# A change to a kernel

A Trainium2 kernel in Tile for eight cores. Each change is traced through the code before it is run; then its result is given, and at the end why.

## The reference

~~~python
import numpy as np
import jax
import jax.numpy as jnp
def _softmax(x, axis=-1):
    return jax.nn.softmax(x, axis=axis)
def _gelu(x):
    return jax.nn.gelu(x, approximate=True)
def _silu(x):
    return jax.nn.silu(x)
def _sigmoid(x):
    return jax.nn.sigmoid(x)
def _layernorm(x, axis=-1, eps=1e-05):
    m = jnp.mean(x, axis=axis, keepdims=True)
    v = jnp.var(x, axis=axis, keepdims=True)
    return (x - m) / jnp.sqrt(v + eps)
def _scatter_add(tgt, idx, src, axis=0):
    return tgt.at[idx].add(src)
def _segment_sum(src, seg, n):
    return jax.ops.segment_sum(src, seg, n)
kernel_name = 'mk_prb_d1_jaxref_r4_4d471f'
def setup_float32(seed: int=0):
    np.random.seed(seed)
    _w = jnp.asarray
    def _L0_attn_setup():
        import jax, jax.numpy as jnp
        import numpy as np
        B, T, D, N, R = (2, 512, 256, 16, 64)
        key = jax.random.key(0)
        ks = jax.random.split(key, 8)
        sc = 0.02
        return {'x': jax.random.normal(ks[0], (B, T, D), jnp.float32), 'W_in': jax.random.normal(ks[1], (2 * D, D), jnp.float32) * sc, 'conv_w': jax.random.normal(ks[2], (D, 3), jnp.float32) * sc, 'W_x': jax.random.normal(ks[3], (R + 2 * N, D), jnp.float32) * sc, 'W_dt': jax.random.normal(ks[4], (D, R), jnp.float32) * sc, 'b_dt': jnp.ones((D,), jnp.float32), 'A_log': jnp.full((D, N), -2.0, jnp.float32), 'D_param': jnp.ones((D,), jnp.float32), 'W_C': jax.random.normal(ks[5], (D, N), jnp.float32) * sc, 'W_out': jax.random.normal(ks[6], (D, D), jnp.float32) * sc}
    _L0_attn_in = _L0_attn_setup()
    def _L0_ffn_setup():
        import jax, jax.numpy as jnp
        import numpy as np
        B, C, D = (2, 512, 256)
        I = 512
        E, K = (8, 2)
        CF = 1.25
        key = jax.random.key(0)
        k1, k2, k3, k4 = jax.random.split(key, 4)
        scale = 0.02
        return {'hidden_states': jax.random.normal(k1, (B, C, D), jnp.float32), 'Wg': jax.random.normal(k2, (E, D), jnp.float32) * scale, 'W1': jax.random.normal(k3, (E, D, 2 * I), jnp.float32) * scale, 'W2': jax.random.normal(k4, (E, I, D), jnp.float32) * scale}
    _L0_ffn_in = _L0_ffn_setup()
    _d = {'L0_attn_x': _L0_attn_in['x'], 'L0_attn_W_in': _L0_attn_in['W_in'], 'L0_attn_conv_w': _L0_attn_in['conv_w'], 'L0_attn_W_x': _L0_attn_in['W_x'], 'L0_attn_W_dt': _L0_attn_in['W_dt'], 'L0_attn_b_dt': _L0_attn_in['b_dt'], 'L0_attn_A_log': _L0_attn_in['A_log'], 'L0_attn_D_param': _L0_attn_in['D_param'], 'L0_attn_W_C': _L0_attn_in['W_C'], 'L0_attn_W_out': _L0_attn_in['W_out'], 'L0_ffn_Wg': _L0_ffn_in['Wg'], 'L0_ffn_W1': _L0_ffn_in['W1'], 'L0_ffn_W2': _L0_ffn_in['W2']}
    _x0 = _d['L0_attn_x']
    _d['L0_attn_x'] = jax.random.normal(jax.random.fold_in(jax.random.key(0), 1), (1, 4096, 256), dtype=_x0.dtype)
    del _x0
    return _d
def reference_float32(L0_attn_x, L0_attn_W_in, L0_attn_conv_w, L0_attn_W_x, L0_attn_W_dt, L0_attn_b_dt, L0_attn_A_log, L0_attn_D_param, L0_attn_W_C, L0_attn_W_out, L0_ffn_Wg, L0_ffn_W1, L0_ffn_W2):
    def _L0_attn_ref(x, W_in, conv_w, W_x, W_dt, b_dt, A_log, D_param, W_C, W_out):
        import jax, jax.numpy as jnp
        import numpy as np
        B, T, D, N, R = (2, 512, 256, 16, 64)
        xz = jnp.einsum('btd,ed->bte', x, W_in)
        xc, z = jnp.split(xz, 2, axis=-1)
        xp = jnp.pad(xc, ((0, 0), (1, 1), (0, 0)))
        xconv = xp[:, :-2] * conv_w[:, 0] + xp[:, 1:-1] * conv_w[:, 1] + xp[:, 2:] * conv_w[:, 2]
        xs = jax.nn.silu(xconv)
        x_dbl = jnp.einsum('btd,ed->bte', xs, W_x)
        dt_param = x_dbl[..., :R]
        Bp = x_dbl[..., R:R + N]
        Cp = x_dbl[..., R + N:]
        dt = jax.nn.softplus(dt_param @ W_dt.T + b_dt) + 1e-05
        A_disc = jnp.exp(-jnp.exp(A_log)[None, None] * dt[..., None])
        Bx = Bp[:, :, None, :] * dt[..., None] * xs[..., None]
        C = Cp @ W_C.T
        def step(s, inp):
            A_t, Bx_t = inp
            s = A_t * s + Bx_t
            return (s, s.sum(-1))
        s0 = jnp.zeros((x.shape[0], D, N), x.dtype)
        _, ssum = jax.lax.scan(step, s0, (A_disc.transpose(1, 0, 2, 3), Bx.transpose(1, 0, 2, 3)))
        ssum = ssum.transpose(1, 0, 2)
        y = C * ssum + D_param * xs
        return jnp.einsum('btd,ed->bte', y, W_out) * jax.nn.silu(z)
    def _L0_ffn_ref(hidden_states, Wg, W1, W2):
        import jax, jax.numpy as jnp
        import numpy as np
        B, C, D = (2, 512, 256)
        I = 512
        E, K = (8, 2)
        CF = 1.25
        Bx, Cx, d = hidden_states.shape
        N = Bx * Cx
        cap = int(N * K * CF / E)
        x = hidden_states.reshape(N, d)
        logits = x @ Wg.T
        top_v, top_i = jax.lax.top_k(logits, K)
        gates = jax.nn.softmax(top_v, axis=-1)
        flat_e = top_i.reshape(N * K)
        gates_f = gates.reshape(N * K)
        tok = jnp.repeat(jnp.arange(N), K)
        onehot = jax.nn.one_hot(flat_e, E, dtype=jnp.int32)
        pos = jnp.cumsum(onehot, axis=0) - 1
        pos_f = jnp.take_along_axis(pos, flat_e[:, None], axis=1)[:, 0]
        keep = pos_f < cap
        pos_safe = jnp.where(keep, pos_f, cap)
        exp_batches = jnp.zeros((E, cap, d), x.dtype).at[flat_e, pos_safe].set(x[tok], mode='drop')
        h = jnp.einsum('ecd,edf->ecf', exp_batches, W1)
        inp, gate = jnp.split(h, 2, axis=-1)
        h = jax.nn.gelu(inp, approximate=False) * gate
        exp_out = jnp.einsum('eci,eid->ecd', h, W2)
        gathered = exp_out[flat_e, jnp.minimum(pos_safe, cap - 1)]
        contrib = jnp.where(keep, gates_f, 0.0)[:, None] * gathered
        out = jax.ops.segment_sum(contrib, tok, num_segments=N)
        return out.reshape(Bx, Cx, d)
    x = L0_attn_x
    xn = _layernorm(x, axis=-1)
    x = x + _L0_attn_ref(xn, L0_attn_W_in, L0_attn_conv_w, L0_attn_W_x, L0_attn_W_dt, L0_attn_b_dt, L0_attn_A_log, L0_attn_D_param, L0_attn_W_C, L0_attn_W_out) + _L0_ffn_ref(xn, L0_ffn_Wg, L0_ffn_W1, L0_ffn_W2)
    return x
_drawn_inputs = setup_float32
def setup_float32(seed=0):
    import zlib
    import numpy as np
    out = dict(_drawn_inputs(seed))
    spreads = {'L0_attn_b_dt': (1.0, 0.6), 'L0_attn_A_log': (-2.0, 0.6), 'L0_attn_D_param': (1.0, 0.6)}
    factors = {'L0_attn_W_in': 8.0,
     'L0_attn_conv_w': 8.0,
     'L0_attn_W_x': 8.0,
     'L0_attn_W_C': 8.0,
     'L0_attn_W_out': 8.0,
     'L0_ffn_Wg': 29.056,
     'L0_ffn_W1': 25.376,
     'L0_ffn_W2': 25.32}
    for name, (base, spread) in spreads.items():
        noise = np.random.default_rng([zlib.crc32(name.encode()), seed]).standard_normal(out[name].shape)
        drawn = base * np.exp(spread * noise) if base else spread * noise
        out[name] = jnp.asarray(drawn.astype(out[name].dtype))
    for name, factor in factors.items():
        out[name] = (out[name] * factor).astype(out[name].dtype)
    return out
def setup_inputs():
    return {k: jnp.asarray(v).astype(jnp.bfloat16) for k, v in setup_float32(0).items()}
def reference(**inputs):
    out = reference_float32(**{k: v.astype(jnp.float32) for k, v in inputs.items()})
    return jax.tree.map(lambda v: v.astype(jnp.bfloat16), out)
~~~

## The kernel

This version passes the check below.

~~~python
import math
from contextlib import ExitStack
import numpy as np
import ml_dtypes
import concourse.bass as bass
import concourse.tile as tile
from concourse import mybir
from concourse.expressions import smax, smin
AF = mybir.ActivationFunctionType
ALU = mybir.AluOpType
AX = mybir.AxisListType
BF = mybir.dt.bfloat16
F32 = mybir.dt.float32
G8 = [list(range(8))]
T, D, E, CAP = 4096, 256, 8, 1280
NK = 4
CHK = T // NK
LN_EPS = 1e-5
DT_EPS = 1e-5
UNITS = [(0, e) for e in range(E)] + [(1, e) for e in (3, 4, 5, 6, 7, 0, 1, 2)]
def input_shard_spec():
    return {}
def _tables(nc):
    bf = ml_dtypes.bfloat16
    ident = np.eye(128, dtype=np.float32)
    upper = np.triu(np.ones((128, 128), np.float32), 1)
    sel = np.zeros((128, 2, 32), np.float32)
    for p in range(128):
        for h in range(2):
            sel[p, h, h * 16 + p // 8] = 1.0
    cst = np.concatenate([ident, upper, sel.reshape(128, 64)], axis=1)
    percore = np.zeros((8, 8, 2), np.float32)
    for c in range(8):
        for p in range(8):
            side, k = divmod(p, 4)
            gone = (side == 0 and k == 0 and c == 0) or (side == 1 and k == 3 and c == 7)
            percore[c, p, 0] = 0.0 if gone else 1.0
            percore[c, p, 1] = 1.0 if p < c else 0.0
    return (nc.inline_tensor(cst.astype(bf), name="cst_tab"),
            nc.inline_tensor(percore, name="percore_tab"))
def kernel(tc, ins, outs):
    nc = tc.nc
    out = outs[0]
    x = ins["L0_attn_x"]
    cst_d, pc_d = _tables(nc)
    V, S, PE, PL = nc.vector, nc.scalar, nc.tensor, nc.gpsimd
    groups = [(0, 1), (1, 4)]
    du_d = [nc.dram_tensor(f"du_d{i}", [16, 4, b - a, 8, 128], BF) for i, (a, b) in enumerate(groups)]
    g_d = nc.dram_tensor("g_d", [8, NK, 128], BF)
    b_d = [nc.dram_tensor(f"b_d{i}", [16, b - a, 8, 128], BF) for i, (a, b) in enumerate(groups)]
    pid = nc.sync.partition_id()
    with ExitStack() as st:
        st.enter_context(tc.manual_schedule())
        cp = st.enter_context(tc.tile_pool(name="const", bufs=1))
        wk = st.enter_context(tc.tile_pool(name="work", bufs=2))
        ps = st.enter_context(tc.tile_pool(name="ps", bufs=2, space=bass.MemoryType.PSUM))
        ph = st.enter_context(tc.tile_pool(name="ph", bufs=1, space=bass.MemoryType.PSUM))
        pacc = st.enter_context(tc.tile_pool(name="pacc", bufs=1, space=bass.MemoryType.PSUM))
        def pst(shape, dt, name):
            return ps.tile(shape, dt, name=name, tag="ps")
        ab = [0]
        def pht(shape, dt, name):
            ab[0] ^= 1
            return ph.tile(shape, dt, name=name, tag=f"ph{ab[0]}")
        warm = cp.tile([128, 512], BF, name="warm")
        V.memset(warm[:], 0.0)
        S.preload_act_table_set("natural_log_exp_and_others")
        x2 = x[0]
        xt = cp.tile([128, NK, D], BF, name="xt")
        xr = x2.rearrange("(k r) d -> r k d", k=NK)
        nc.sync.dma_start(xt[:], xr[bass.ds(pid * 128, 128)])
        win = cp.tile([128, 4, D], BF, name="win")
        S.dma_start(win[:], ins["L0_attn_W_in"][:, :].rearrange("(a p) d -> p a d", p=128))
        cst = cp.tile([128, 320], BF, name="cst")
        PL.dma_start(cst[:], cst_d[:, :])
        ident = cst[:, 0:128]
        upper = cst[:, 128:256]
        sel = cst[:, 256:320].rearrange("p (h m) -> p h m", h=2)
        cw = cp.tile([128, 2, 3], BF, name="cw")
        S.dma_start(cw[:], ins["L0_attn_conv_w"][:, :].rearrange("(a p) d -> p a d", p=128))
        hal = cp.tile([8, D], BF, name="hal")
        pc = cp.tile([8, 2], F32, name="pc")
        nc.sync.dma_start(pc[:], pc_d[bass.ds(pid, 1)].rearrange("o p c -> (o p) c"))
        nc.sync.dma_start(hal[0:1], x2[bass.ds(smax(pid * 128 - 1, 0), 1)])
        nc.sync.dma_start(hal[1:4], x2[bass.ds(pid * 128 + CHK - 1, 2 * CHK + 1)][0:2 * CHK + 1:CHK])
        nc.sync.dma_start(hal[4:7], x2[bass.ds(pid * 128 + 128, 2 * CHK + 1)][0:2 * CHK + 1:CHK])
        nc.sync.dma_start(hal[7:8], x2[bass.ds(smin(pid * 128 + 128 + 3 * CHK, T - 1), 1)])
        wx = cp.tile([96, D], BF, name="wx")
        S.dma_start(wx[:], ins["L0_attn_W_x"][:, :])
        wg = cp.tile([8, D], BF, name="wg")
        nc.sync.dma_start(wg[:], ins["L0_ffn_Wg"][:, :])
        wdt = cp.tile([128, 2, 64], BF, name="wdt")
        PL.dma_start(wdt[:], ins["L0_attn_W_dt"][:, :].rearrange("(a p) d -> p a d", p=128))
        bdt = cp.tile([1, D], BF, name="bdt")
        PL.dma_start(bdt[:], ins["L0_attn_b_dt"][:][None])
        wc = cp.tile([128, 2, 128], BF, name="wc")
        PL.memset(wc[:], 0.0)
        PL.dma_start(wc[:, :, 96:112], ins["L0_attn_W_C"][:, :].rearrange("(a p) d -> p a d", p=128))
        alog = cp.tile([128, 2, 2], BF, name="alog")
        for h in range(2):
            for nh in range(2):
                nc.sync.dma_start(alog[:, h, nh:nh + 1],
                                  ins["L0_attn_A_log"][bass.ds(pid * 16 + h * 128, 16), nh * 8:nh * 8 + 8][:, :, None])
        dpr = cp.tile([128, 2], BF, name="dpr")
        PL.dma_start(dpr[:], ins["L0_attn_D_param"][:].rearrange("(a p) -> p a", p=128))
        wout = cp.tile([128, 2, D], BF, name="wout")
        PL.dma_start(wout[:], ins["L0_attn_W_out"][:, :].rearrange("(a p) d -> p a d", p=128))
        w1, w2 = {}, {}
        def load_expert(e, eng=nc.sync, part=None):
            if part != 1:
                w1[e] = wk.tile([128, 2, 1024], BF, name="w1", bufs=5)
                w2[e] = wk.tile([128, 4, D], BF, name="w2", bufs=5)
            if part != 1:
                eng.dma_start(w1[e][:], ins["L0_ffn_W1"][e].rearrange("(k p) f -> p k f", p=128))
            if part != 0:
                eng.dma_start(w2[e][:], ins["L0_ffn_W2"][e].rearrange("(k p) f -> p k f", p=128))
        load_expert(0)
        load_expert(1)
        ones = cp.tile([128, 512], BF, name="ones")
        PL.memset(ones[:], 1.0)
        cbias = cp.tile([128, 1], F32, name="cbias")
        V.memset(cbias[:], LN_EPS)
        mv = cp.tile([128, NK + 1, 2], F32, name="mv")
        V.memset(mv[:, 0], 1.0)
        wxT = cp.tile([128, 2, 112], BF, name="wxT")
        V.memset(wxT[:], 0.0)
        cwf = cp.tile([128, 2, 3], F32, name="cwf")
        V.tensor_copy(cwf[:], cw[:])
        dg = cp.tile([128, 2, 3, 128], BF, name="dg")
        for a in range(2):
            for j in range(3):
                V.tensor_scalar(dg[:, a, j], ident, cwf[:, a, j:j + 1], None, op0=ALU.mult)
        def transposes(src_views):
            pt = pst([128, 8, 128], BF, "pt")
            for q, v in enumerate(src_views):
                PE.transpose(pt[:, q], v, ident)
            return pt
        def spin(n):
            dum = pst([128, 512], F32, "dum")
            for _ in range(n):
                PE.matmul(dum[:], warm[:, 0:128], warm[:], start=True, stop=True)
        spin(8)
        wcT = cp.tile([128, 2, 2, 3, 128], BF, name="wcT")
        pws = []
        for dk in range(2):
            pw = pht([128, 2, 512], F32, "pw")
            for a in range(2):
                PE.matmul(pw[:, a, 0:384], win[:, a, dk * 128:dk * 128 + 128], dg[:, a].rearrange("p j e -> p (j e)"), start=True, stop=True)
            pws.append(pw)
        S.copy(wcT[:, 0].rearrange("p a j e -> p a (j e)"), pws[0][:, :, 0:384])
        wdT = cp.tile([64, 2, 128], BF, name="wdT")
        wgT = cp.tile([128, 2, 8], BF, name="wgT")
        stt = cp.tile([128, NK + 1, 6], F32, name="stt")
        lnv = cp.tile([128, NK + 1], F32, name="lnv")
        rstd = cp.tile([128, NK + 1], F32, name="rstd")
        xn = cp.tile([128, NK, D], BF, name="xn")
        hn = cp.tile([8, D], BF, name="hn")
        xnT = cp.tile([128, 2, NK, 132], BF, name="xnT")
        def stats(k):
            V.bn_stats(stt[:, k + 1], xt[:, k])
            V.bn_aggr(mv[:, k + 1], stt[:, k + 1])
        def norm(k):
            V.tensor_scalar(xn[:, k], xt[:, k], mv[:, k + 1, 0:1], rstd[:, k + 1:k + 2], op0=ALU.subtract, op1=ALU.mult)
        def rs(q0, q1):
            S.activation(lnv[:, q0:q1], mv[:, q0:q1, 1], AF.Ln, bias=cbias[:])
            S.activation(rstd[:, q0:q1], lnv[:, q0:q1], AF.Exp, scale=-0.5)
        xs = cp.tile([128, 2, 512], BF, name="xs")
        xd = cp.tile([112, 512], BF, name="xd")
        du = [cp.tile([128, 4, b - a, 128], BF, name=f"du{i}") for i, (a, b) in enumerate(groups)]
        xT = cp.tile([128, NK, 2, 128], BF, name="xT")
        wzT = cp.tile([128, 2, 2, 128], BF, name="wzT")
        woT = cp.tile([128, 2, 2, 128], BF, name="woT")
        wcpT = cp.tile([128, 2, 128], BF, name="wcpT")
        sz = cp.tile([128, NK, D], BF, name="sz")
        class Coll:
            def __init__(self, stream, outs_):
                self.ctx = tc.collective(replica_groups=G8, shared_outs=outs_, sems=1, stream=stream)
                self.cc = self.ctx.__enter__()
                self.outs, self.n = outs_, 0
            def send(self, o, i, **kw):
                self.n += self.cc.remote_dma_broadcast_einops(o, i, remote_sem=self.cc.sems[0], **kw)
            def done(self):
                self.cc.wait_inc(self.cc.sems[0], self.n, acquire=self.outs)
                self.ctx.__exit__(None, None, None)
        def conv(g, part=None, pcv=None):
            k0, k1 = groups[g]
            w = (k1 - k0) * 128
            if pcv is None:
                pcv = pht([128, 2, 512], F32, "pcv")
            for a in (range(2) if part is None else (part,)):
                i = 0
                for j in range(3):
                    for dk in range(2):
                        PE.matmul(pcv[:, a, 0:w], wcT[:, dk, a, j], xnT[:, dk, k0:k1, 1 + j:129 + j], start=(i == 0), stop=(i == 5))
                        i += 1
            if part != 0:
                S.activation(xs[:, :, k0 * 128:k1 * 128], pcv[:, :, 0:w], AF.Silu)
            return pcv
        pds = {}
        def xdbl(g):
            k0, k1 = groups[g]
            cs, w = slice(k0 * 128, k1 * 128), (k1 - k0) * 128
            pxd = pst([112, 512], F32, "pxd")
            for a in range(2):
                PE.matmul(pxd[:, 0:w], wxT[:, a], xs[:, a, cs], start=(a == 0), stop=(a == 1))
            V.tensor_copy(xd[:, cs], pxd[:, 0:w])
            pd = pht([128, 2, 512], F32, "pd")
            for a in range(2):
                PE.matmul(pd[:, a, 0:w], bdt[:, a * 128:a * 128 + 128], ones[0:1, 0:w], start=True, stop=False)
                PE.matmul(pd[:, a, 0:w], wdT[:, a], xd[0:64, cs], start=False, stop=True)
            pds[g] = pd
        def dtu(g, part):
            k0, k1 = groups[g]
            cs, w = slice(k0 * 128, k1 * 128), (k1 - k0) * 128
            duf = du[g][:].rearrange("p q k t -> p q (k t)")
            if part == 0:
                pds[g] = (pds[g], wk.tile([128, 2, 384], F32, name="sp", bufs=1))
                S.activation(pds[g][1][:, :, 0:w], pds[g][0][:, :, 0:w], AF.Softplus)
                return
            sp = pds[g][1]
            V.tensor_scalar(duf[:, 0:2], sp[:, :, 0:w], DT_EPS, None, op0=ALU.add)
            V.tensor_tensor(duf[:, 2:4], duf[:, 0:2], xs[:, :, cs], op=ALU.mult)
        def fw(g, cc):
            k0, k1 = groups[g]
            cc.send(b_d[g][:], xd[64:80, k0 * 128:k1 * 128].rearrange("p (k t) -> p k t", k=k1 - k0), repeat="R n k t -> S n k R t")
            cc.send(du_d[g][:], du[g][:], rearrange="R (S a) q k t -> S a q k R t")
            cc.done()
        ld = {}
        def big(name):
            return wk.tile([128, 2, CHK], BF, name=name)
        def c_load(k):
            g = 0 if k < 1 else 1
            kk = k - groups[g][0]
            dtb, ub, bb = big("dtb"), big("ub"), big("bb")
            for nh in range(2):
                nc.sync.dma_start(dtb[:, nh], du_d[g][:, nh, kk].rearrange("a r t -> a (r t)")[:, None].to_broadcast([16, 8, CHK]))
                nc.sync.dma_start(bb[:, nh], b_d[g][nh * 8:nh * 8 + 8, kk].rearrange("n r t -> n (r t)")[None].to_broadcast([16, 8, CHK]))
                nc.sync.dma_start(ub[:, nh], du_d[g][:, 2 + nh, kk].rearrange("a r t -> a (r t)")[:, None].to_broadcast([16, 8, CHK]))
            ld[k] = (dtb, ub, bb)
        stats(0)
        early = pacc.tile([128, 8, 128], BF, name="early", tag="b1")
        for k in range(NK):
            for dk in range(2):
                PE.transpose(early[:, 2 * k + dk], xt[:, k, dk * 128:dk * 128 + 128], ident)
        pw_ = pst([128, 8, 128], BF, "pw_")
        for a in range(2):
            PE.transpose(pw_[:, a, 0:96], wx[:, a * 128:a * 128 + 128], ident[0:96, 0:96])
            PE.transpose(pw_[0:64, 2 + a], wdt[:, a], ident)
        late = pacc.tile([128, 8, 128], BF, name="late", tag="b0")
        for dk in range(2):
            for a in range(2):
                PE.transpose(late[:, 2 * dk + a], win[:, 2 + a, dk * 128:dk * 128 + 128], ident)
                PE.transpose(late[:, 4 + 2 * dk + a], wout[:, a, dk * 128:dk * 128 + 128], ident)
        spin(5)
        stats(1)
        stats(2)
        V.tensor_scalar(hal[:], hal[:], pc[:, 0:1], None, op0=ALU.mult)
        V.bn_stats(stt[0:8, 0], hal[:])
        V.bn_aggr(mv[0:8, 0], stt[0:8, 0])
        rs(0, 2)
        S.copy(wcT[:, 1].rearrange("p a j e -> p a (j e)"), pws[1][:, :, 0:384])
        stats(3)
        rs(2, 5)
        S.copy(wxT[:, :, 0:80], pw_[:, 0:2, 0:80])
        S.copy(wxT[:, :, 96:112], pw_[:, 0:2, 80:96])
        S.copy(wdT[:], pw_[0:64, 2:4])
        S.preload_act_table_set("silu_and_others")
        norm(0)
        V.tensor_scalar(hn[:], hal[:], mv[0:8, 0, 0:1], rstd[0:8, 0:1], op0=ALU.subtract, op1=ALU.mult)
        pxn = pht([128, 8, 128], BF, "pxn")
        for dk in range(2):
            PE.transpose(pxn[:, dk], xn[:, 0, dk * 128:dk * 128 + 128], ident)
            PE.transpose(pxn[:, 2 + dk, 0:8], hn[:, dk * 128:dk * 128 + 128], ident[0:8, 0:8])
        spin(2)
        V.tensor_copy(xnT[:, :, 0, 2:130], pxn[:, 0:2])
        V.tensor_copy(xnT[:, :, :, 1], pxn[:, 2:4, 0:4])
        V.tensor_copy(xnT[:, :, :, 130], pxn[:, 2:4, 4:8])
        cfw = Coll("fw", [du_d[0][:], b_d[0][:]])
        for k in range(1, NK):
            norm(k)
        V.tensor_copy(wzT[:].rearrange("p a b d -> p (a b) d"), late[:, 0:4])
        V.tensor_copy(woT[:].rearrange("p a b d -> p (a b) d"), late[:, 4:8])
        conv(0)
        pt = transposes([xn[:, k, dk * 128:dk * 128 + 128] for dk in range(2) for k in range(1, NK)])
        spin(2)
        S.preload_act_table_set("softplus")
        xdbl(0)
        V.tensor_copy(xnT[:, :, 1:NK, 2:130], pt[:, 0:6].rearrange("p (a k) t -> p a k t", a=2))
        V.tensor_copy(xT[:].rearrange("p k a t -> p (k a) t"), early[:])
        dtu(0, 0)
        S.preload_act_table_set("silu_and_others")
        dtu(0, 1)
        fw(0, cfw)
        c_load(0)
        pw_ = pst([128, 4, 128], BF, "pw_")
        for a in range(2):
            PE.transpose(pw_[:, a, 0:8], wg[:, a * 128:a * 128 + 128], ident[0:8, 0:8])
            PE.transpose(pw_[:, 2 + a], wc[:, a], ident)
        V.tensor_copy(wgT[:], pw_[:, 0:2, 0:8])
        V.tensor_copy(wcpT[:], pw_[:, 2:4])
        pcv = conv(1, 0)
        lps = pst([128, NK + 1, 8], F32, "lps")
        for k in range(NK):
            for dk in range(2):
                PE.matmul(lps[:, k], xT[:, k, dk], wgT[:, dk], start=(dk == 0), stop=(dk == 1))
        for dk in range(2):
            PE.matmul(lps[:, NK], ones[:, 0:128], wgT[:, dk], start=(dk == 0), stop=(dk == 1))
        conv(1, 1, pcv)
        sw = cp.tile([128, 8], F32, name="sw")
        lg = cp.tile([128, NK, 8], F32, name="lg")
        tmp = cp.tile([128, NK, 8], F32, name="tmp")
        sh = [128, NK, 8]
        V.tensor_copy(sw[:], lps[:, NK])
        V.tensor_tensor(tmp[:], sw[:, None, :].to_broadcast(sh), mv[:, 1:NK + 1, 0:1].to_broadcast(sh), op=ALU.mult)
        V.tensor_tensor(lg[:], lps[:, 0:NK], tmp[:], op=ALU.subtract)
        V.tensor_tensor(lg[:], lg[:], rstd[:, 1:NK + 1, None].to_broadcast(sh), op=ALU.mult)
        top = cp.tile([128, NK, 8], F32, name="top")
        for k in range(NK):
            V.max(top[:, k], lg[:, k])
        mask = cp.tile([128, NK, 8], BF, name="mask")
        V.tensor_tensor(mask[:], lg[:], top[:, :, 1:2].to_broadcast(sh), op=ALU.is_ge)
        cps = pst([1, 32], F32, "cps")
        PE.matmul(cps[:], ones[:, 0:1], mask[:].rearrange("p k e -> p (k e)"), start=True, stop=True)
        ex = cp.tile([128, NK, 8], F32, name="ex")
        V.tensor_tensor(ex[:], lg[:], top[:, :, 0:1].to_broadcast(sh), op=ALU.subtract)
        V.tensor_tensor(tmp[:, :, 0], top[:, :, 1], top[:, :, 0], op=ALU.subtract)
        V.scalar_tensor_tensor(ex[:], ex[:], 2.0, tmp[:, :, 0:1].to_broadcast(sh), op0=ALU.mult, op1=ALU.subtract)
        S.activation(ex[:], ex[:], AF.Tanh, scale=0.5)
        cnt = cp.tile([1, 32], BF, name="cnt")
        V.tensor_copy(cnt[:], cps[:])
        cnts = cp.tile([8, NK, 8], BF, name="cnts")
        cc = Coll("cnt", [cnts[:]])
        cc.send(cnts[:].rearrange("r k e -> r (k e)"), cnt[:], repeat="R p f -> S (R p) f")
        cc.done()
        load_expert(2, PL)
        load_expert(3, PL)
        for q in range(2):
            pz = pst([128, 2, 256], F32, "pz") if q else pht([128, 2, 256], F32, "pz")
            for k in range(2):
                for dk in range(2):
                    PE.matmul(pz[:, k], xnT[:, dk, 2 * q + k, 2:130], wzT[:, dk].rearrange("p a e -> p (a e)"), start=(dk == 0), stop=(dk == 1))
            S.activation(sz[:, 2 * q:2 * q + 2], pz[:], AF.Silu)
        S.preload_act_table_set("softplus")
        cfw = Coll("fw", [du_d[1][:], b_d[1][:]])
        xdbl(1)
        dtu(1, 0)
        S.preload_act_table_set("exp_and_others")
        sc = cp.tile([128, 2, 2], F32, name="sc")
        S.activation(sc[:], alog[:], AF.Exp)
        S.mul(sc[:], sc[:], -1.0)
        dpf = cp.tile([128, 2], F32, name="dpf")
        V.tensor_copy(dpf[:], dpr[:])
        cm = cp.tile([128, 2, 512], BF, name="cm")
        dxs = cp.tile([128, 2, 512], BF, name="dxs")
        for a in range(2):
            V.tensor_scalar(dxs[:, a], xs[:, a], dpf[:, a:a + 1], None, op0=ALU.mult)
        acc = cp.tile([8, NK, 8], F32, name="acc")
        preb = cp.tile([8, NK, 8], BF, name="preb")
        acf = cp.tile([8, NK, 8], BF, name="acf")
        acl = cp.tile([8, NK, 8], BF, name="acl")
        keep = cp.tile([128, NK, 8], F32, name="keep")
        gt = cp.tile([128, NK, 8], BF, name="gt")
        gT = cp.tile([8, NK, 128], BF, name="gT")
        gb = [cp.tile([128, 8, 256], BF, name=f"gb{q}") for q in range(2)]
        esel = cp.tile([8, 2, 128], BF, name="esel")
        gp = {}
        def gate_a():
            V.tensor_scalar(ex[:], ex[:], 0.5, 0.5, op0=ALU.mult, op1=ALU.add)
            V.tensor_tensor(ex[:], ex[:], mask[:], op=ALU.mult)
            V.memset(acc[:, 0], 0.0)
            for k in range(1, NK):
                V.tensor_tensor(acc[:, k], acc[:, k - 1], cnts[:, k - 1], op=ALU.add)
            V.tensor_scalar(preb[:], cnts[:], pc[:, 1:2], None, op0=ALU.mult)
            V.tensor_copy(acf[:], acc[:])
            V.tensor_tensor(acl[:], acc[:], acf[:], op=ALU.subtract)
            pps = pst([128, 32], F32, "pps")
            PE.matmul(pps[:], upper, mask[:].rearrange("p k e -> p (k e)"), start=True, stop=False)
            for i, t_ in enumerate((preb, acf, acl)):
                PE.matmul(pps[:], ones[0:8, 0:128], t_[:].rearrange("p k e -> p (k e)"), start=False, stop=(i == 2))
            gp["pps"] = pps
            V.tensor_copy(esel[:], ident[0:8, 0:2, None].to_broadcast([8, 2, 128]))
        def gate_b():
            V.tensor_scalar(keep[:].rearrange("p k e -> p (k e)"), gp["pps"][:], float(CAP), None, op0=ALU.is_lt)
            V.tensor_tensor(gt[:], ex[:], keep[:], op=ALU.mult)
            gps = pst([8, NK, 128], BF, "gps")
            for k in range(NK):
                PE.transpose(gps[:, k], gt[:, k], ident)
            gp["gps"] = gps
        def gb_load(q):
            nc.sync.dma_start(gb[q][:], g_d[:, 2 * q:2 * q + 2].rearrange("e k t -> e (k t)")[None].to_broadcast([128, 8, 256]))
        def gate_c():
            V.tensor_copy(gT[:], gp["gps"][:])
            nc.sync.dma_start(g_d[:], gT[:])
            gb_load(0)
        oacc = [pacc.tile([128, 2, D], F32, name=f"oacc{q}", tag=f"b{q}") for q in range(2)]
        for q in range(2):
            PE.matmul(oacc[q][:], ident, xt[:, 2 * q:2 * q + 2], start=True, stop=False, skip_group_check=True)
        hins, hhs, xgs, pjs, pgs = {}, {}, {}, {}, {}
        NU = len(UNITS)
        def u_inp(u):
            q, e = UNITS[u]
            hins[u] = wk.tile([128, 4, 256], BF, name="hin", bufs=6)
            pi = ph.tile([128, 4, 256], F32, name="pi", tag="ph1" if u == 1 else "ph0")
            for f in range(4):
                for dk in range(2):
                    PE.matmul(pi[:, f], w1[e][:, dk, f * 128:f * 128 + 128], xnT[:, dk, 2 * q:2 * q + 2, 2:130], start=(dk == 0), stop=(dk == 1))
            S.activation(hins[u][:], pi[:], AF.Gelu)
        def u_pg(u):
            q, e = UNITS[u]
            pgs[u] = pst([128, 2, 128], F32, "pg")
            PE.matmul(pgs[u][:], esel[:, e], gT[:, 2 * q:2 * q + 2], start=True, stop=True)
        def u_xg(u):
            q, e = UNITS[u]
            sh_ = [128, 2, 2, 128]
            xg = wk.tile(sh_, BF, name="xg", bufs=3)
            xgs[u] = xg
            if u in pgs:
                V.tensor_tensor(xg[:], xnT[:, :, 2 * q:2 * q + 2, 2:130], pgs.pop(u)[:, None].to_broadcast(sh_), op=ALU.mult)
            else:
                g = gb[q][:, None, e].rearrange("p o (k t) -> p o k t", k=2)
                PL.tensor_tensor(xg[:], xnT[:, :, 2 * q:2 * q + 2, 2:130], g.to_broadcast(sh_), op=ALU.mult)
        def u_gate(u):
            q, e = UNITS[u]
            pjs[u] = ph.tile([128, 4, 256], F32, name="pj", tag="ph1")
            xg = xgs.pop(u)
            for f in range(4):
                for dk in range(2):
                    PE.matmul(pjs[u][:, f], w1[e][:, dk, 512 + f * 128:640 + f * 128], xg[:, dk], start=(dk == 0), stop=(dk == 1))
        def u_mul(u):
            hhs[u] = wk.tile([128, 4, 256], BF, name="hh", bufs=3)
            V.tensor_tensor(hhs[u][:], pjs.pop(u)[:], hins.pop(u)[:], op=ALU.mult)
        def u_out(u):
            q, e = UNITS[u]
            for k in range(2):
                for f in range(4):
                    PE.matmul(oacc[q][:, k], hhs[u][:, f, k * 128:k * 128 + 128], w2[e][:, f], start=False, stop=False, skip_group_check=True)
        sprev, ats, bxs = {}, {}, {}
        def c_exp(k, i0=0, i1=4):
            for i in range(i0, i1):
                h, nh = divmod(i, 2)
                at = wk.tile([128, CHK], F32, name="at", bufs=8)
                S.activation(at[:], ld[k][0][:, h], AF.Exp, scale=sc[:, h, nh:nh + 1])
                ats[k, i] = at
        def c_bx(n):
            k, i = divmod(n, 4)
            h, nh = divmod(i, 2)
            bx = wk.tile([128, CHK], BF, name="bx", bufs=5)
            (V if n < 2 else PL).tensor_tensor(bx[:], ld[k][1][:, h], ld[k][2][:, nh], op=ALU.mult)
            bxs[k, i] = bx
        def c_scan(k, i):
            s = wk.tile([128, CHK], BF, name=f"s{i}")
            init = sprev[k - 1, i][:, CHK - 1:CHK] if k else 0.0
            V.tensor_tensor_scan(s[:], ats[k, i][:], bxs[k, i][:], init, op0=ALU.mult, op1=ALU.add)
            sprev[k, i] = s
        srs, pos = {}, {}
        sums = {}
        def c_pe(k, i):
            if i == 0:
                sums[k] = [pst([32, 512], F32, "pss") for _ in range(2)]
            for q in range(2):
                o = sums[k][q][:]
                PE.matmul(o, sel[:, i // 2], sprev[k, i][:, q * 512:q * 512 + 512], start=(i == 0), stop=(i == 3))
        def c_sum(k):
            ss = wk.tile([32, 8, 128], BF, name="ss")
            for q in range(2):
                o = sums[k][q][:]
                S.copy(ss[:, 4 * q:4 * q + 4].rearrange("p r t -> p (r t)"), o)
            sr = cp.tile([128, 2, 128], BF, name=f"sr{k}")
            cb = Coll("bw", [sr[:]])
            cb.send(sr[:], ss[:], rearrange="R (h a) S t -> S (R a) h t", sizes={"h": 2})
            cb.done()
            srs[k] = sr
        def c_fin(k):
            y = wk.tile([128, 2, 128], BF, name="y")
            kt = slice(k * 128, k * 128 + 128)
            V.tensor_tensor(y[:], srs[k][:], cm[:, :, kt], op=ALU.mult)
            V.tensor_tensor(y[:], y[:], dxs[:, :, kt], op=ALU.add)
            pos[k] = pst([128, 256], F32, "po")
            for a in range(2):
                PE.matmul(pos[k][:], y[:, a], woT[:, a].rearrange("p a e -> p (a e)"), start=(a == 0), stop=(a == 1))
        def c_res(k):
            res = wk.tile([128, 256], F32, name="res")
            V.tensor_tensor(res[:], pos.pop(k)[:], sz[:, k], op=ALU.mult)
            return res
        ob = cp.tile([128, NK, D], BF, name="ob")
        def outp(k, res, tag):
            V.tensor_tensor(ob[:, k], oacc[k // 2][:, k % 2], res[:], op=ALU.add)
            og = wk.tile([128, 8, D], BF, name="og", tag=tag)
            co = Coll("out", [og[:]])
            co.send(og[:], ob[:, k], repeat="R p f -> S p R f")
            co.done()
            nc.sync.dma_start(out[0, k * CHK:(k + 1) * CHK].rearrange("(r p) d -> p r d", p=128), og[:])
        def cmat(a):
            pC = pst([128, 512], F32, "pC")
            PE.matmul(pC[:], wcpT[96:112, a], xd[96:112], start=True, stop=True, tile_position=(96, 0))
            S.copy(cm[:, a], pC[:])
        nb = [0]
        nu = [0]
        reload_ = {0: 5, 1: 6, 2: 7, 8: 0, 9: 1, 10: 2}
        early_in = {3: (5,), 4: (7,), 7: (9,), 8: (11,), 11: (13,)}
        late_in = {0: (4,), 3: (6,), 4: (8,), 7: (10,), 8: (12,), 11: (14,), 12: (15,)}
        def mult(k=None, fin=None):
            u = nu[0]
            nu[0] += 1
            if fin is not None:
                c_fin(fin)
            u_mul(u)
            if u + 1 < NU:
                u_gate(u + 1)
            for v in early_in.get(u, ()):
                u_inp(v)
            if u in (4, 8):
                c_exp(u // 4 + 1)
            if k is not None:
                sums_of(k)
            u_out(u)
            if u in reload_:
                load_expert(reload_[u])
            for v in late_in.get(u, ()):
                u_inp(v)
            if u + 2 < NU:
                u_xg(u + 2)
        def bx(n=1):
            for _ in range(n):
                if nb[0] < 16:
                    c_bx(nb[0])
                    nb[0] += 1
        def sums_of(k):
            for i in range(4):
                c_pe(k, i)
            c_sum(k)
        def e_blk(*ki):
            for k, i in ki:
                c_exp(k, i, i + 1)
        rss = {}
        c_exp(0, 0, 3)
        gate_a()
        gate_b()
        bx(2)
        gate_c()
        dtu(1, 1)
        fw(1, cfw)
        load_expert(4, part=0)
        c_load(1)
        load_expert(4, part=1)
        gb_load(1)
        u_inp(0)
        c_scan(0, 0)
        u_pg(0)
        u_inp(1)
        spin(10)
        u_xg(0)
        u_pg(1)
        u_inp(2)
        u_gate(0)
        u_inp(3)
        bx(2)
        c_scan(0, 1)
        e_blk((0, 3), (1, 0), (1, 1), (1, 2), (1, 3))
        cmat(0)
        cmat(1)
        u_xg(1)
        mult()
        c_scan(0, 2)
        bx()
        mult()
        c_scan(0, 3)
        bx()
        mult()
        c_load(2)
        c_scan(1, 0)
        bx()
        mult(k=0)
        c_scan(1, 1)
        bx()
        mult()
        c_scan(1, 2)
        bx()
        mult()
        c_scan(1, 3)
        bx()
        c_load(3)
        mult(fin=0)
        c_scan(2, 0)
        bx()
        rss[0] = c_res(0)
        mult(k=1)
        c_scan(2, 1)
        bx()
        mult()
        c_scan(2, 2)
        bx()
        mult()
        outp(0, rss[0], "og")
        c_scan(2, 3)
        bx()
        mult(fin=1)
        c_scan(3, 0)
        outp(1, c_res(1), "og")
        bx(2)
        mult(k=2)
        c_scan(3, 1)
        c_scan(3, 2)
        mult()
        c_scan(3, 3)
        mult(fin=2, k=3)
        rss[2] = c_res(2)
        mult()
        mult()
        c_fin(3)
        outp(2, rss[2], "og")
        outp(3, c_res(3), "og")
~~~

## The check

Each version is built for the chip and then run in the instruction-level simulator with its race detector on. The run must end, and the outputs must be finite and agree with the reference within bounds. A version can fail by a data race, a semaphore race, a deadlock, NaN or inf, wrong values, a read of memory that it has not written, or a refusal by the build. The simulator fills memory that was never written with NaN and refuses most reads of bytes that still belong to an earlier tile. Tile gives a tile its slot at its first write; tiles of one tag take their slots in the order in which the code first writes them, while other ready work may be reordered; a deadlock over slots is found when the kernel is built.

## Change 1, to the kernel above

~~~diff
--- before.py
+++ after.py
@@ -452,14 +452,19 @@
             init = sprev[k - 1, i][:, CHK - 1:CHK] if k else 0.0
             V.tensor_tensor_scan(s[:], ats[k, i][:], bxs[k, i][:], init, op0=ALU.mult, op1=ALU.add)
             sprev[k, i] = s
+            if i == 3:
+                c_add(k, 1)
         srs, pos = {}, {}
-        sums = {}
-        def c_pe(k, i):
-            if i == 0:
-                sums[k] = [pst([32, 512], F32, "pss") for _ in range(2)]
-            for q in range(2):
-                o = sums[k][q][:]
-                PE.matmul(o, sel[:, i // 2], sprev[k, i][:, q * 512:q * 512 + 512], start=(i == 0), stop=(i == 3))
+        sums, sas = {}, {}
+        def c_add(k, h):
+            sa = ats[k, 2 * h + 1][:].bitcast(BF)[:, 0:CHK]
+            V.tensor_tensor(sa, sprev[k, 2 * h][:], sprev[k, 2 * h + 1][:], op=ALU.add)
+            sas[k, h] = sa
+        def c_pe(k):
+            sums[k] = [pst([32, 512], F32, "pss") for _ in range(2)]
+            for h in range(2):
+                for q in range(2):
+                    PE.matmul(sums[k][q][:], sel[:, h], sas[k, h][:, q * 512:q * 512 + 512], start=(h == 0), stop=(h == 1))
         def c_sum(k):
             ss = wk.tile([32, 8, 128], BF, name="ss")
             for q in range(2):
@@ -507,6 +512,8 @@
             u_mul(u)
             if u + 1 < NU:
                 u_gate(u + 1)
+            if u + 2 < NU:
+                u_xg(u + 2)
             for v in early_in.get(u, ()):
                 u_inp(v)
             if u in (4, 8):
@@ -518,16 +525,13 @@
                 load_expert(reload_[u])
             for v in late_in.get(u, ()):
                 u_inp(v)
-            if u + 2 < NU:
-                u_xg(u + 2)
         def bx(n=1):
             for _ in range(n):
                 if nb[0] < 16:
                     c_bx(nb[0])
                     nb[0] += 1
         def sums_of(k):
-            for i in range(4):
-                c_pe(k, i)
+            c_pe(k)
             c_sum(k)
         def e_blk(*ki):
             for k, i in ki:
@@ -564,6 +568,7 @@
         c_scan(0, 2)
         bx()
         mult()
+        c_add(0, 0)
         c_scan(0, 3)
         bx()
         mult()
@@ -577,30 +582,33 @@
         c_scan(1, 2)
         bx()
         mult()
+        c_add(1, 0)
         c_scan(1, 3)
         bx()
         c_load(3)
         mult(fin=0)
         c_scan(2, 0)
         bx()
+        mult(k=1)
         rss[0] = c_res(0)
-        mult(k=1)
         c_scan(2, 1)
         bx()
         mult()
         c_scan(2, 2)
         bx()
         mult()
+        c_add(2, 0)
         outp(0, rss[0], "og")
         c_scan(2, 3)
         bx()
         mult(fin=1)
         c_scan(3, 0)
-        outp(1, c_res(1), "og")
         bx(2)
         mult(k=2)
+        outp(1, c_res(1), "og")
         c_scan(3, 1)
         c_scan(3, 2)
+        c_add(3, 0)
         mult()
         c_scan(3, 3)
         mult(fin=2, k=3)
~~~

### Trace

1. Hunks in order.
 - `c_scan`: when `i == 3` it also calls `c_add(k, 1)`.
 - `c_add`: new VectorE add of two `s` tiles into the first bytes of an `at` tile, viewed as bf16. It uses tags `at` (bufs 8) and `s0`..`s3` (bufs 2).
 - `c_pe(k)`: two matmuls per `pss` tile instead of four, with the moving operand from `sas`. PSUM tag `ps` (bufs 2).
 - `mult`: `u_xg(u + 2)` moves up to follow `u_gate(u + 1)`. Tag `xg` (bufs 3).
 - `sums_of`: one call to `c_pe`.
 - Main sequence: `c_add(k, 0)` placed for k = 0..3, `c_res(0)` moved after `mult(k=1)`, and `outp(1, c_res(1), "og")` moved after `mult(k=2)`. Tags `ps`, `res`, `og`.

2. Names and shapes. `c_scan` names `c_add` before its definition in the text, but the first `c_scan(0, 0)` call runs long after both exist. `at` is `[128, CHK]` F32, which is 4096 bytes per partition. Its bf16 view has 2048 columns, and `[:, 0:CHK]` keeps 1024 of them, bytes 0 to 2047. Both inputs are `[128, CHK]` BF, so the shapes match. The operands are SBUF, start at partition 0 and are element-aligned, so no two-quadrant input arises. The body of `bitcast` is not printed; the line relies on it scaling the last dimension and staying attached to the tile.

3. Arithmetic. The old code summed `sel[:, i // 2]` times s for i = 0..3. `sel[:, 0]` served i = 0 and 1, `sel[:, 1]` served i = 2 and 3. The new code adds s0+s1 and s2+s3 first and then applies `sel[:, h]`. The sum is the same, with one extra bf16 rounding per pair (about 2^-9 relative). The result is copied to bf16 `ss` anyway, so the error is of the size already present.

4. Does each `c_add` overwrite `at` values still needed? `c_add(k, 0)` writes `ats[k, 1]`, whose only other reader is `c_scan(k, 1)`. By hand: `c_add(0, 0)` follows `c_scan(0, 2)`, `c_add(1, 0)` follows `c_scan(1, 2)`, `c_add(2, 0)` follows `c_scan(2, 2)`, and `c_add(3, 0)` follows `c_scan(3, 2)`. `c_add(k, 1)` writes `ats[k, 3]` right after the scan that read it, and it also reads that scan's output `s3`. The Trainium skill warns that a same-engine VectorE read-after-write is not safe without a wait. The dependence here goes through the tiles `s` and `at`, and Tile tracks RAW and WAR and emits the semaphores.

5. Is every `sas` entry made before `c_pe` reads it? `c_pe(0)` is in unit 3, after `c_scan(0, 3)`. `c_pe(1)` is in unit 7, after `c_scan(1, 3)` and unit 6. `c_pe(2)` is in unit 11, and `c_scan(2, 3)` precedes unit 10. `c_pe(3)` is in unit 13, directly after `c_scan(3, 3)`. All eight entries exist.

6. The `at` tiles now live longer, so are eight slots enough? Tiles (0,0)..(1,3) fill the slots. `if u in (4, 8): c_exp(u // 4 + 1)` writes (2,0)..(2,3) in unit 4, after the last readers of (0,0)..(0,3), which are `c_scan(0, *)` and `c_pe(0)` in unit 3. Unit 8 writes (3,*), after the last readers of (1,*), which are `c_scan(1, *)` and `c_pe(1)` in unit 7. Each release belongs to earlier code, so ScalarE waits on PE work that does not wait on that ScalarE work. There is no third reuse.

7. The `s{i}` slots: s of k=2 takes the slot of k=0. Its readers are `c_add(0, *)` and the initial value of `c_scan(1, i)`, both earlier on VectorE. PE no longer reads `s`, so a wait disappears together with its access.

8. PSUM groups. `sums[k]` is two tiles of 2048 bytes, one bank each. The order is h=0 on q0 and q1, then h=1 on q0 and q1, so the interleaved groups lie in different banks and neither `start=True` clears the other's bits. `sel[:, h]` is [128, 32] and the moving operand is [128, 512] bf16.

9. Moved `c_res(0)`: could tag `ps` deadlock? `c_fin(0)` in unit 6 writes `po`. Unit 7 then asks for two `pss` slots out of two while `po` still lacks its reader, which the code writes only after `mult(k=1)`. The first write of one `pss` must therefore wait for `c_res(0)` on VectorE. What stands before `c_res(0)` there? `c_scan(2, 0)`, with `at` from unit 4 and its `bx` issued earlier, and `u_mul(7)`, which needs `u_gate(7)` from unit 6 and an `hh` slot freed by `u_out(4)`. Neither depends on the waiting matmul or anything behind it. `c_res(0)` itself needs `po`, `sz` and a `res` slot, all available. Since tag order binds only first writes, the add-free VectorE work can proceed and the slot comes free: a stall without a cycle.

10. The same question for `c_res(1)`. `po` of k=1 is written in unit 10 and `c_pe(2)` is in unit 11. VectorE has `c_scan(3, 0)` and `u_mul(11)` ahead of `c_res(1)`. `u_mul(11)` needs `u_gate(11)` of unit 10; `c_scan(3, 0)` needs `c_exp(3)` of unit 8 and `bx` number 12. None leads back to the `pss` matmuls. The unchanged `mult(fin=2, k=3)` followed by `c_res(2)` has this shape too.

11. Moved `u_xg`. In unit u it writes `xg` of u+2 into the slot of u-1, last read by `u_gate(u - 1)`, issued in unit u-2. It reads `xnT` and `gb[q]`; `gb_load(1)` is issued before the units begin. GpSimd has no PSUM operand here, as the `pgs` branch covers only units 0 and 1. `u_gate(u + 2)` runs a unit later, so its producer still precedes it.

12. Moved `outp(1, ...)`. It reads `oacc[0]`, whose last accumulation is `u_out(7)`; units 8 and up write `oacc[1]`, another bank. `og` has two slots and this is its second tile. The `bw` collective of k=2 now precedes the `out` collective of k=1 identically on every core, on different streams. The body of `tc.collective` is not printed, but each of these is entered and completed in place. `res` 0 is consumed by `outp(0)` before `res` 1 is made.

13. Weighing. No cycle, unordered access or unwritten read follows from the printed lines. The riskiest new access is the bf16 view inside `at`, kept live until `c_pe(k)`. The order of units 3 and 7 before the `c_exp` calls of units 4 and 8 closes it, provided the view counts as an access of its tile. The two `po`/`pss` overlaps come next and resolve on VectorE. The forecast is a pass, with the remaining doubt on the view and the slot order.

Verdict before the run: it passes the check (chance of passing: 84 in 100).

### Result

The version passed the check.

## Why change 1 passed

A near version gave wrong values:

~~~text
AssertionError: relative error 2.519230e-02 > 2e-2
assert 0.02519230374038763 < 0.02
~~~

From that version to this one:

~~~diff
--- before.py
+++ after.py
@@ -458,6 +458,6 @@
         sums, sas = {}, {}
         def c_add(k, h):
-            sa = sprev[k, 2 * h]
-            V.tensor_tensor(sa[:], sprev[k, 2 * h][:], sprev[k, 2 * h + 1][:], op=ALU.add)
+            sa = ats[k, 2 * h + 1][:].bitcast(BF)[:, 0:CHK]
+            V.tensor_tensor(sa, sprev[k, 2 * h][:], sprev[k, 2 * h + 1][:], op=ALU.add)
             sas[k, h] = sa
         def c_pe(k):
~~~

The sum of a pair must be put somewhere while both scan outputs are still needed. `c_scan` takes its carry from the last column of the previous chunk: `init = sprev[k - 1, i][:, CHK - 1:CHK] if k else 0.0`. So the last column of every `s` tile that has a next chunk must keep its own scan until that chunk's scan has read it. The passing lines write the sum into `ats[k, 2 * h + 1][:].bitcast(BF)[:, 0:CHK]` instead. That `at` tile is dead: its scan, `c_scan(k, 2 * h + 1)`, comes before `c_add(k, h)`.

The near version has `sa = sprev[k, 2 * h]` and adds in place. After `c_add(0, 0)`, column 1023 of `sprev[0, 0]` holds s0+s1, and `c_scan(1, 0)` starts from it. The same happens to i = 0 and i = 2 for k = 1, 2 and 3. The values are finite and ordered, so the message is a relative error of 2.519230e-02 against 2e-2. It names no tile, but this destination is the only difference between the versions. That the excess is small likely reflects the decay of a wrong start along the chunk (not run).

In the kernel before the change, `c_pe` only read the `s` tiles, so the carry was safe. The rule comes from the code: the carry column of `s` has a later reader.

The trace in hindsight. Steps 4 and 7 decided it: step 4 shows the overwritten `at` tile has no other reader left after its scan, and step 7 lists "the initial value of `c_scan(1, i)`" as a reader of `s`. Step 7 uses that reader for slot release; the trace does not ask whether the sum leaves the carry column intact, which is the risk the near version met. Step 2 rested on the unprinted `bitcast`, step 12 on the unprinted `tc.collective`. The pass settles, for build and simulator, the doubt about the bf16 view and the `po`/`pss` slot waits of steps 9 and 10; behaviour on a chip was not run.

To carry over. When a change adds an in-place or reused-buffer write to fold partial results, list every later reader of the overwritten tile, including a scan's carry column read by the next chunk, and check that the destination has none.
